# A change to a kernel

A Trainium2 kernel in raw Bass. Each change is traced through the code before it is run; then its result is given, and at the end why.

## The inputs

From the reference program:

~~~python
kernel_name = 'mk_recurrent_d1_jaxref_r8_7c90e2'
_drawn_inputs = setup_inputs
def setup_inputs(seed: int=0):
    np.random.seed(seed)
    _w = jnp.asarray
    def _L0_attn_setup():
        import jax, jax.numpy as jnp
        import numpy as np
        D_MODEL = 256
        NUM_HEADS = 16
        HEAD_DIM = D_MODEL // NUM_HEADS
        SCALE = HEAD_DIM ** (-0.5)
        ALPHA = 1.0
        key = jax.random.key(seed)
        ks = jax.random.split(key, 9)
        B, T = (2, 256)
        s = 0.02
        w = lambda k: jax.random.normal(k, (D_MODEL, D_MODEL), jnp.float32) * s
        b = lambda k: jax.random.normal(k, (D_MODEL,), jnp.float32) * s
        return {'x': jax.random.normal(ks[0], (B, T, D_MODEL), jnp.float32), 'q_w': w(ks[1]), 'q_b': b(ks[2]), 'k_w': w(ks[3]), 'k_b': b(ks[4]), 'v_w': w(ks[5]), 'v_b': b(ks[6]), 'o_w': w(ks[7]), 'o_b': b(ks[8])}
    _L0_attn_in = _L0_attn_setup()
    def _L0_ffn_setup():
        import jax, jax.numpy as jnp
        import numpy as np
        NUM_EXPERTS = 8
        HIDDEN = 256
        INTER = 256
        TOP_K = 2
        key = jax.random.key(seed)
        ks = jax.random.split(key, 7)
        hidden_states = jax.random.normal(ks[0], (4, 256, HIDDEN), dtype=jnp.float32)
        gate_w = jax.random.normal(ks[1], (HIDDEN, NUM_EXPERTS), dtype=jnp.float32) * 0.02
        fc1_w = jax.random.normal(ks[2], (NUM_EXPERTS, HIDDEN, INTER), dtype=jnp.float32) * 0.02
        fc1_b = jnp.zeros((NUM_EXPERTS, INTER), dtype=jnp.float32)
        fc2_w = jax.random.normal(ks[3], (NUM_EXPERTS, INTER, HIDDEN), dtype=jnp.float32) * 0.02
        fc2_b = jnp.zeros((NUM_EXPERTS, HIDDEN), dtype=jnp.float32)
        alpha = jax.random.normal(ks[4], (NUM_EXPERTS,), dtype=jnp.float32)
        return {'hidden_states': hidden_states, 'gate_w': gate_w, 'fc1_w': fc1_w, 'fc1_b': fc1_b, 'fc2_w': fc2_w, 'fc2_b': fc2_b, 'alpha': alpha}
    _L0_ffn_in = _L0_ffn_setup()
    _d = {'L0_attn_x': _L0_attn_in['x'], 'L0_attn_q_w': _L0_attn_in['q_w'], 'L0_attn_q_b': _L0_attn_in['q_b'], 'L0_attn_k_w': _L0_attn_in['k_w'], 'L0_attn_k_b': _L0_attn_in['k_b'], 'L0_attn_v_w': _L0_attn_in['v_w'], 'L0_attn_v_b': _L0_attn_in['v_b'], 'L0_attn_o_w': _L0_attn_in['o_w'], 'L0_attn_o_b': _L0_attn_in['o_b'], 'L0_ffn_gate_w': _L0_ffn_in['gate_w'], 'L0_ffn_fc1_w': _L0_ffn_in['fc1_w'], 'L0_ffn_fc1_b': _L0_ffn_in['fc1_b'], 'L0_ffn_fc2_w': _L0_ffn_in['fc2_w'], 'L0_ffn_fc2_b': _L0_ffn_in['fc2_b'], 'L0_ffn_alpha': _L0_ffn_in['alpha']}
    _x0 = _d['L0_attn_x']
    _d['L0_attn_x'] = jax.random.normal(jax.random.fold_in(jax.random.key(seed), 1), (4, 1024, 256), dtype=_x0.dtype)
    del _x0
    return _d
def setup_inputs(seed=0):
    import zlib
    import numpy as np
    out = dict(_drawn_inputs(seed))
    spreads = {'L0_ffn_fc1_b': (0.0, 0.8), 'L0_ffn_fc2_b': (0.0, 0.8)}
    factors = {'L0_attn_q_w': 8.0,
     'L0_attn_q_b': 8.0,
     'L0_attn_k_w': 8.0,
     'L0_attn_k_b': 8.0,
     'L0_attn_v_w': 8.0,
     'L0_attn_v_b': 8.0,
     'L0_attn_o_w': 8.0,
     'L0_attn_o_b': 8.0,
     'L0_ffn_gate_w': 8.0,
     'L0_ffn_fc1_w': 8.0,
     'L0_ffn_fc2_w': 8.0,
     'L0_ffn_alpha': 8.0}
    for name, (base, spread) in spreads.items():
        noise = np.random.default_rng([zlib.crc32(name.encode()), seed]).standard_normal(out[name].shape)
        drawn = base * np.exp(spread * noise) if base else spread * noise
        out[name] = jnp.asarray(drawn.astype(out[name].dtype))
    for name, factor in factors.items():
        out[name] = (out[name] * factor).astype(out[name].dtype)
    return out
~~~

## The kernel

This version passes the check below. Parts that the changes do not touch are left out, as marked.

~~~python
import concourse.bass as bass
from concourse import mybir
from contextlib import ExitStack
fp32 = mybir.dt.float32
bf16 = mybir.dt.bfloat16
i32 = mybir.dt.int32
ALU = mybir.AluOpType
ACT = mybir.ActivationFunctionType
AX = mybir.AxisListType
P = 128
B, T, D = 4, 1024, 256
W = D + 1
H, HD = 16, 16
E = 8
KT = D // P
TB = T // P
NT = B * TB
HQ = 4
NQ = B * H // HQ
# ... lines 20 to 22 left out
NEG = -3.0e38
BANK = 512
# ... lines 25 to 32 left out
for ib in range(TB):
    width = P * (ib + 1)
    if width > BANK:
        PIECES += [(ib, 0, h, 1, BANK) for h in range(HQ)]
        width -= BANK
    PIECES += [(ib, P * (ib + 1) - width, h, BANK // width, width) for h in range(0, HQ, BANK // width)]
NP = len(PIECES)
TYPES = [[[(0, h, 0)] for h in range(HQ)]]
for jb in range(1, TB // 2):
    TYPES.append([[(jb, h, 0), (TB - jb, h, T - P * jb)] for h in range(HQ)])
TYPES.append([[(TB // 2, h, 0), (TB // 2, h + 1, T // 2)] for h in range(0, HQ, 2)])
NTY = len(TYPES)
UNITS = [(k, n, parts) for k, units in enumerate(TYPES) for n, parts in enumerate(units)]
NU = 2 * len(UNITS)
LAST_OF_TYPE = [2 * sum(len(u) for u in TYPES[:k + 1]) for k in range(NTY)]
SLOT = {(k, u): HQ * (k % 2) + ((u + 2) % HQ if k == 0 else u) for k, u, _ in UNITS}
NSLOT = 2 * HQ
# ... lines 50 to 56 left out
PIECE_BANKS = SCORE_BANKS = 3
assert len(BATCH_AFTER) == len(ITEMS_BEFORE_BATCH) == NTY and len(ITEMS_AFTER) == NU
# ... lines 59 to 68 left out
def stream(ahead, more=2):
    items = [("piece", ahead, i) for i in range(AHEAD if ahead else 0, NP)]
    items += [("piece", ahead + 1, i) for i in range(AHEAD_OF_MAXIMA)] + [("maxima", ahead, 0)]
    items += [("piece", ahead + 1, i) for i in range(AHEAD_OF_MAXIMA, AHEAD)]
    return [item for item in items if item[1] <= more]
PRO = len(stream(0))
SKIP = 16
WIN = len(stream(1))
assert WIN % PIECE_BANKS == 0 and NU % SCORE_BANKS == 0 and WIN == sum(ITEMS_AFTER)
AUG = 3
ROUNDS = 4
FIRST_TAIL = 1 + AUG * ROUNDS
LAST_ITEM = PRO + 1 + WIN * (NQ - 2) + len(stream(1, more=1))
MOVE_FROM = 2
PADS_FROM = MOVE_FROM + 1
# ... lines 84 to 100 stand in the diff
assert CHUNKS * CT == TB
PLAIN = 1
HALF = CT // 2
WARMING = 16
FIRST_BANK = (6, 3)
ZERO_TILES = E
KEY_WEIGHTS = ("wk", "kb")
WEIGHTS = ("wq", "qb", "wv", "gate")
CONSTS = ("idb", "mask", "maskT")
LATE_CONSTS = ("num", "before", "alpha", "wo", "ob", "vb")
NCONST = len(CONSTS) + len(LATE_CONSTS) + 2 * AUG
DEEP = 4
DEEP_Y = 8
# ... lines 114 to 135 stand in the diff
    items = stream(1, more=NQ - 1 - q)
    return items[:COUNTS_AT] + [("counts", 0, 0)] + items[COUNTS_AT:] if q == 0 else items
def items_at(i, n):
    steps = 8 * CHUNKS * (B - PLAIN)
    at = 8 * i + n
    count = lambda k: max(0, -(-(k - SKIP) * PRO // (steps - SKIP)))
    return count(at + 1) - count(at)
def is_last(q):
    return isinstance(q, int) and q == NQ - 1
def in_turn(ahead, what):
    for m in range(AHEAD_OF_PRODUCT):
        ahead(m)
    for m in range(NT // 2):
        what(m)
        if m + AHEAD_OF_PRODUCT < NT // 2:
            ahead(m + AHEAD_OF_PRODUCT)
def attention_moe_kernel(nc, x, wqT, wkT, wvT, woT, qb, kb, vb, ob, gate, w1, b1, w2, b2, alpha,
# ... lines 153 to 156 left out
    with ctx:
# ... lines 158 to 161 left out
        k_parts = nc.dram_tensor("k_parts", [NSPLIT, NQ * QF, T], bf16).ap()
        q_parts = nc.dram_tensor("q_parts", [NSPLIT, NQ * QF, T], bf16).ap()
        xn_dram = nc.dram_tensor("xn_dram", [B * T, D], fp32).ap()
        a_dram = nc.dram_tensor("a_dram", [B * D, T], fp32).ap()
        sum_dram = nc.dram_tensor("sum_dram", [NQ * HQ, T], fp32).ap()
        inv_dram = nc.dram_tensor("inv_dram", [NQ * HQ, T], fp32).ap()
        xs_dram = nc.dram_tensor("xs_dram", [(SLOTS + E) * P, W], fp32).ap()
# ... lines 169 to 182 left out
        w1_sb = sb("w1_sb", [P, E * KT, D])
# ... lines 184 to 190 left out
        v_all = sb("v_all", [P, NQ, TB, QF])
# ... lines 192 to 194 left out
        tile_expert = sb("tile_expert", [P, SLOTS], i32)
        y_row_of = sb("y_row_of", [P, SLOTS], i32)
# ... lines 197 to 204 left out
        ARENA = 16 * 1024 + CH
        arena = sb("arena", [P, ARENA])
        at = [0]
        def cut(cols, dt=fp32):
            words = cols if dt == fp32 else cols // 2
            a = arena[:, at[0]:at[0] + words]
            at[0] += words
            assert at[0] <= ARENA
            return a if dt == fp32 else a.bitcast(dt)
        def cut_parts():
            return [cut(NSPLIT * BANK, bf16).rearrange("p (s t) -> p s t", s=NSPLIT) for _ in range(4)]
        parts = [cut_parts()]
        xnT = [cut(KT * BANK).rearrange("p (k t) -> p k t", k=KT) for _ in range(CHUNKS)]
        last_parts = at[0]
        parts += [cut_parts()]
        after_probs = at[0]
        xb = [cut(CT * D).rearrange("p (t d) -> p t d", d=D) for _ in range(CHUNKS)]
        xnb = [cut(CT * D).rearrange("p (t d) -> p t d", d=D) for _ in range(CHUNKS)]
        whole = [[cut(BANK) for _ in range(4)] for _ in range(CHUNKS)]
        at[0] = ARENA - 2 * E * D
        gat = [cut(NT * E).rearrange("p (t e) -> p t e", e=E) for _ in range(6)]
        counts = cut(2 * NT * E).rearrange("p (h t e) -> p h t e", h=2, e=E)
        ahead_in, of_tile = counts[:, 0, :, :], counts[:, 1, :, :]
        col = [cut(NT) for _ in range(8)]
        need = cut(E * NT).rearrange("p (e k) -> p e k", e=E)
        ahead = cut(E * E).rearrange("p (e f) -> p e f", e=E)
        full = cut(SLOTS * (E - 1)).rearrange("p (n e) -> p n e", e=E - 1)
        some = [cut(E) for _ in range(3)]
        pad_f, past = [cut(E) for _ in range(2)]
        expert_f = cut(SLOTS)
        picked_b = cut(NT * E, bf16).rearrange("p (t e) -> p t e", e=E)
        tiles, base, upto = some
        upto_tile = gat[5]
        slot_f = cut(NT * 2).rearrange("p (t k) -> p t k", k=2)
        at[0] = 0
        probs = [cut(T) for _ in range(NSLOT)]
        assert at[0] == after_probs and HQ * T <= last_parts
        oT = cut(T)
        ob_rows = oT[:, 0:D].bitcast(bf16).rearrange("p (h d) -> p h d", h=2)
        ob_rest = oT[:, D:2 * D]
        vb_wide = probs[NSLOT - 1][:, T - D:T]
        ob_parts = oT[:, 2 * D:2 * D + NSPLIT * D // 2].bitcast(bf16).rearrange("p (s d) -> p s d", s=NSPLIT)
        inverse = cut(KT * T).rearrange("p (k t) -> p k t", k=KT)
        x_move = cut(CH * W).rearrange("p (t d) -> p t d", d=W)
        assert at[0] <= ARENA - 2 * E * D
        at[0] = ARENA - 2 * E * D
        b1_sb = cut(E * D).rearrange("p (e n) -> p e n", e=E)
# ... lines 252 to 262 stand in the diff
        ya = cut_pairs(DEEP)
        assert at[0] <= NSLOT * T
        at[0] = NSLOT * T + T
        ya += cut_pairs(DEEP_Y - DEEP)
        assert at[0] <= ARENA
        at[0] = 0
        gsum = [cut(2 * D) for _ in range(DEEP)]
        so = [cut(2 * D) for _ in range(DEEP)]
        assert at[0] <= after_moe
        aug = sb("aug", [P, 2 * AUG, HQ, T], bf16)
        k_aug = [aug[:, n, :, :] for n in range(AUG)]
        q_aug = [aug[:, AUG + n, :, :] for n in range(AUG)]
# ... lines 275 to 277 left out
        v_q = [sb(f"v_q{n}", [P, TB, HQ, 2 * HD]) for n in range(AUG)]
        sums = sb("sums", [P, B, P])
        mxa = sb("mxa", [P, HQ, TB + TB // 2])
        mrest = sb("mrest", [P, HQ, TB])
        msplit = sb("msplit", [P, NSPLIT * TB * HQ], bf16)
        mT = sb("mT", [NSPLIT * TB * HQ, P], bf16)
# ... lines 284 to 290 left out
        def bank(n, k=1):
            return ps[:, n * BANK:(n + k) * BANK]
        def piece_bank(base, i):
            return bank(((base if isinstance(base, int) else PRO) + i) % PIECE_BANKS)
        def score_bank(q, i):
            return bank(i % 6) if is_last(q) else bank(PIECE_BANKS + i % SCORE_BANKS)
# ... lines 297 to 307 left out
        passed = sem("passed")
        gap_ready = sem("gap_ready"); gexp_ready = sem("gexp_ready")
        picked = sem("picked"); counts_out = sem("counts_out"); shares_ready = sem("shares_ready")
        route_step = sem("route_step"); summed = sem("summed"); bases_ready = sem("bases_ready"); routed = sem("routed")
# ... lines 312 to 314 left out
        moe_w_in = sem("moe_w_in")
        ones_set = sem("ones_set"); vq_ready = sem("vq_ready")
        aug_in = [sem(f"aug_in{n}") for n in range(AUG)]
        piece_done = sem("piece_done"); piece_used = sem("piece_used")
        m_split = sem("m_split"); mT_ready = sem("mT_ready"); m_in = sem("m_in")
        s_done = sem("s_done"); exp_done = sem("exp_done")
        pv_done = sem("pv_done"); o_out = sem("o_out")
        o_stored = sem("o_stored"); sums_in = sem("sums_in"); inverse_ready = sem("inverse_ready")
        inverse_out = sem("inverse_out"); inverse_in = sem("inverse_in"); a_normed = sem("a_normed")
        xg_in = [sem(f"xg_in{n}") for n in range(CH)]
        t1_done = sem("t1_done"); xgT_out = sem("xgT_out"); l1_done = sem("l1_done"); h_out = sem("h_out")
        g_done = sem("g_done"); w1_ready = sem("w1_ready"); l2_done = sem("l2_done")
        y_out = sem("y_out"); y_stored = [sem(f"y_stored{n}") for n in range(STEP)]
# ... lines 328 to 353 left out
        def _(sp):
            for c in range(CHUNKS):
                sp.sem_inc(parts_out[c], 16 * 4)
                sp.sem_inc(xn_out[c], 16)
            sp.sem_inc(o_stored, 16 * 2 * HQ)
            def load_x_chunk(b, c):
                sp.dma_start(xb[c], x_t[:, bass.ds(TB * b + CT * c, CT), :]).then_inc(x_in[c], 16)
# ... lines 361 to 363 left out
            sp.sem_inc(x_in[0], 16)
# ... lines 365 to 377 left out
            def store_normalised(i, b, c):
                sp.wait_ge(xn_ready, i + 1)
                sp.wait_ge(xn_half, 1)
                sp.dma_start(xn_t[:, bass.ds(TB * b + CT * c, CT), :], xnb[c]).then_inc(xn_out[c], 16)
# ... lines 382 to 424 left out
            def store_head(q, h):
                sp.wait_ge(o_out, q + 2)
                row = 2 * HD * h
                sp.dma_start(a_dram[bass.ds(QF * q + HD * h, HD), :], oT[row:row + HD, :]).then_inc(o_stored, 16)
# ... lines 429 to 436 left out
            def load_sums(lo, hi):
                sp.wait_ge(o_stored, 16 * 2 * HQ * (HQ * hi + 1))
# ... lines 439 to 442 left out
            def load_inverses(n, b, first, count):
                sp.wait_ge(inverse_out, 16 * n + 16)
                if b > 0:
                    sp.wait_ge(a_normed, b)
                per = P // HD
                for g in range(first, first + count):
                    row = inv_dram[KT * per * b + g:KT * per * b + g + 1, :]
                    sp.dma_start(inverse[HD * g:HD * (g + 1), :, :],
                                 bass.AP(row.tensor, row.offset, [[0, HD], [per * T, KT], [1, T]])
                                 ).then_inc(inverse_in, 16)
# ... lines 453 to 462 left out
            def window(q, n, also=lambda: None):
                if q + 2 < NQ:
                    for g in range(2 * len(K_PART)):
                        sp.wait_ge(s_done, NU * q + 1 + PACE * g // 2)
                        load_rows(q + 2, (n + 2) % AUG, g)
# ... lines 468 to 470 left out
                if q + 1 < NQ:
                    load_maxima(q + 1, (n + 1) % AUG)
            window(0, 0)
            per = E // ROUNDS
            for q in range(1, FIRST_TAIL):
                window(q, q % AUG)
                t, r = (q - 1) // AUG, (q - 1) % AUG
                if r < per:
                    e = per * t + r
                    for dst, src in ((w1_sb, w1), (w2_sb, w2)):
                        sp.dma_start(dst[:, e * KT:(e + 1) * KT, :],
                                     src[e, :, :].rearrange("(k p) n -> p k n", p=P)).then_inc(moe_w_in, 16)
                else:
                    sp.wait_ge(routed, 1)
                    sp.wait_ge(pads_ready, 1)
                    for dst, src in ((b1_sb, b1), (b2_sb, b2)):
                        sp.dma_start(dst[:, per * t:per * (t + 1), :],
                                     src[:, per * t:per * (t + 1), :]).then_inc(moe_w_in, 16)
            load_sums(0, B - 1)
            for q in range(FIRST_TAIL, NQ - 1):
                window(q, q % AUG)
            sp.wait_ge(scattered, 16 * 2 * NT)
            sp.wait_ge(xs_zero, 32 + 16 * E)
            def load_tile(n, j):
                sp.wait_ge(t1_done, n + 1)
                if n >= CH:
                    sp.wait_ge(row_taken, n - CH + 1)
                sp.dma_start(x_move[:, j, :], xs_dram[bass.ts(n, P), :]).then_inc(xg_in[j], 16)
            for j in range(CH):
                load_tile(j, j)
            window(NQ - 1, (NQ - 1) % AUG)
            store_inverses(0, 0, B - 1)
            sp.wait_ge(vq_ready, HQ * (B - 1) + 1)
            load_a(0)
            load_inverses(0, 0, 0, P // HD)
            load_a(1)
            load_a(2)
            def load_x_pair(m):
                sp.dma_start(x_all[:, bass.ts(m, 2), :], x_t[:, bass.ts(m, 2), :]).then_inc(x_all_in, 16)
            pairs = iter(range(NT // 2))
            for n in range(CH, SLOTS):
                load_tile(n, n % CH)
                if n in range(5, 9):
                    load_inverses(0, 1, 2 * (n - 5), 2)
                elif n in range(9, 13):
                    store_head(NQ - 1, n - 9)
                elif n == 14:
                    load_sums(B - 1, B)
                elif n == 15:
# ... lines 520 to 527 stand in the diff
                    if n == X_PAIRS_BESIDE[0]:
                        sp.wait_ge(s_done, NU * NQ + 1)
                    load_x_pair(next(pairs))
            def load_y(m, j):
                sp.dma_start(ya[j].rearrange("p t k d -> p t (k d)"), y_t[:, 2 * m:2 * m + 2, :]).then_inc(ya_in[j], 16)
            for j in range(STEP):
                sp.wait_ge(y_stored[j], 16 * len(range(j, SLOTS, STEP)))
# ... lines 535 to 546 left out
        def _(pool):
            pool.sem_inc(split_done, 8)
            nc.gpsimd.memset(zeros, 0.0).then_inc(zeros_set, 1)
            for n in range(AUG):
# ... lines 551 to 557 left out
            with pool.Fori(0, B) as b:
# ... lines 559 to 564 left out
            def next_v(q, n):
                pool.wait_ge(pv_done, NTY * q + 3)
                take_v(q + 1, (n + 1) % AUG)
# ... lines 568 to 576 left out
            pool.dma_start(xs_t[:, SLOTS - ZERO_TILES:SLOTS, 1:W], many_zeros(ZERO_TILES)).then_inc(xs_zero, 16)
            pool.dma_start(xs_t[:, SLOTS - ZERO_TILES:SLOTS, 0:1], spare[:, :, 0:1].bitcast(fp32),
# ... lines 579 to 600 left out
            pool.sem_inc(summed, 1)
# ... lines 602 to 615 left out
            pool.sem_inc(routed, 1)
            next_v(1, 1)
            def clear_pads(e, q):
# ... lines 619 to 623 left out
                nc.gpsimd.indirect_dma_start(
                    out=xs_dram, in_=blank[:, 0:W], in_offset=None,
                    out_offset=bass.IndirectOffsetOnAxis(ap=pad_slot[:, e:e + 1], axis=0)).then_inc(xs_zero, 16)
# ... lines 627 to 662 left out
            for n in range(SLOTS):
# ... lines 664 to 667 left out
                nc.gpsimd.indirect_dma_start(
                    out=y_dram, in_=ysb[n % STEP], in_offset=None,
                    out_offset=bass.IndirectOffsetOnAxis(ap=y_row_of[:, n:n + 1], axis=0)).then_inc(y_stored[n % STEP], 16)
        @block.scalar
        def _(act):
            act.sem_inc(proj_out, 2)
            act.sem_inc(exp_done, SCORE_BANKS)
            act.sem_inc(o_out, 1)
            act.sem_inc(xgT_out, 2)
# ... lines 677 to 679 left out
            def take_transposed(i, c, k):
                act.wait_ge(xpose_done, 2 * i + k + 3)
                nc.scalar.activation(xnT[c][:, k, :], bank(6), ACT.Copy).then_inc(xT_ready, 1)
# ... lines 683 to 694 left out
            def take_values(i, b, c, t):
# ... lines 696 to 698 left out
                nc.scalar.activation(logits[:, TB * b + CT * c + t, :], bank(7)[:, D:D + E], ACT.Copy).then_inc(v_out, 1)
            def chunk(b, c, more):
                i = CHUNKS * b + c
                act.wait_ge(parts_out[c], 64 * b + 64)
                for n, (side, m) in enumerate(SIDES):
# ... lines 704 to 708 left out
                    elif i > 0:
# ... lines 710 to 731 left out
            def evacuate(q):
                act.wait_ge(o_stored, 16 * 2 * HQ * (q + 1))
                act.wait_ge(pv_done, NTY * q + NTY + 3)
                nc.scalar.activation(oT, bank(6, 2), ACT.Copy).then_inc(o_out, 1)
            def window(q, first=False):
                for i in range(NU):
# ... lines 738 to 741 left out
                    if k == 0 and i == 0:
                        act.wait_ge(pv_done, NTY * q + 1)
                    elif k == 0 and SLOT[k, u] == 0 and i % 2 == 0:
                        act.wait_ge(pv_done, NTY * q + 3)
                    elif k > 1 and u == 0 and i % 2 == 0:
                        act.wait_ge(pv_done, NTY * q + k + 2)
                    act.wait_ge(s_done, NU * q + i + 2)
                    nc.scalar.activation(probs[SLOT[k, u]][:, half], score_bank(q, i), ACT.Exp).then_inc(exp_done, 1)
                    if i == EVACUATE and 0 < q < NQ - 1:
# ... lines 751 to 755 left out
            for q in range(1, NQ):
                window(q)
            nc.scalar.activation(std[:, :], veps[:, :], ACT.Gelu)
            def x_evacuate(n, j):
                act.wait_ge(t1_done, n + 1 + CH)
                nc.scalar.activation(xgT[j % CH], bank(j % 2)[:, 0:D], ACT.Copy).then_inc(xgT_out, 1)
            def gelu(n, j):
                act.wait_ge(h_out, n + 3)
# ... lines 764 to 776 stand in the diff
                act.wait_ge(ya_in[m % DEEP_Y], 16 * (m // DEEP_Y) + 16)
                if m >= DEEP:
                    act.wait_ge(sg_done, m - DEEP + 1)
                for i in range(2):
                    ins = nc.scalar.activation(gsum[j][:, i * D:(i + 1) * D], ya[m % DEEP_Y][:, i, 0, :], ACT.Identity,
                                               scale=weight[:, 2 * m + i, 0:1])
# ... lines 783 to 788 left out
        def _(dve):
            dve.sem_inc(piece_used, PIECE_BANKS)
            dve.sem_inc(h_out, 2)
            dve.sem_inc(y_out, 2)
            def statistics(i, b, c):
                dve.wait_ge(x_in[c], 16 * b + 16)
                if not isinstance(i, int) or i >= CHUNKS:
# ... lines 796 to 802 left out
                dve.sem_inc(passed, 1)
# ... lines 804 to 814 left out
            def rest(i, c, n):
# ... lines 816 to 818 left out
                nc.vector.scalar_tensor_tensor(whole[c][n], bank(4 + n % 2), (kbs_sb, qb_sb)[side][:, m:m + 1],
# ... lines 820 to 830 left out
            mparts = [msplit[:, s * TB * HQ:(s + 1) * TB * HQ].rearrange("p (h t) -> p h t", t=TB)
                      for s in range(NSPLIT)]
            def reduce_piece(s, banks, piece):
# ... lines 834 to 837 left out
                if masked_by_vector(piece):
                    if lo > 0:
                        low = HQ + h // heads - (h + heads - 1)
                        dve.wait_ge(piece_used, s - low + PIECE_BANKS + 1)
                    for head in range(heads):
                        row = banks[:, head * width:(head + 1) * width]
                        begin = mxa[:, h + head, TB // 2 + ib:TB // 2 + ib + 1] if lo > 0 else NEG
# ... lines 845 to 847 left out
                    ins.then_inc(piece_used, 1)
                else:
                    nc.vector.tensor_reduce(mxa[:, h:h + heads, col_], src, AX.X, ALU.max).then_inc(piece_used, 1)
            def split_maxima(q, s):
                dve.wait_ge(piece_used, s + PIECE_BANKS + 1)
# ... lines 853 to 859 left out
            def take_maxima(q, s, banks):
# ... lines 861 to 863 left out
                nc.vector.tensor_copy(mT[:, :], banks.bitcast(bf16)[0:NSPLIT * TB * HQ, 0:P]).then_inc(mT_ready, 1)
                dve.wait_ge(mT_ready, q + 1)
                dve.sem_inc(piece_used, 1)
            def invert_sums(b):
                nc.vector.reciprocal(sums[:, b, :], sums[:, b, :]).then_inc(inverse_ready, 1)
            def take_counts(s, banks):
# ... lines 870 to 872 left out
                dve.sem_inc(piece_used, 1)
            def follow_item(q, base, i, item):
                what, d, piece = item
# ... lines 876 to 897 left out
            nc.vector.tensor_copy(xnT[0][:, 1, :], bank(FIRST_BANK[1])).then_inc(xT_ready, 1)
# ... lines 899 to 948 left out
            def place_bases():
# ... lines 950 to 967 left out
                after(nc.vector.tensor_reduce(base, ahead, AX.X, ALU.add))
                yield
                settled()
                after(nc.vector.tensor_tensor(upto, base, tiles, ALU.add))
                nc.vector.tensor_scalar(base, base, float(P), None, ALU.mult).then_inc(bases_ready, 1)
            def place_tiles():
                settled()
                dve.wait_ge(bases_ready, 1)
                after(nc.vector.tensor_tensor(full, spread(tile_index, E - 1), over(upto[:, 0:E - 1], SLOTS),
                                              ALU.is_ge))
                yield
                settled()
                after(nc.vector.tensor_reduce(expert_f, full, AX.X, ALU.add))
                yield
                settled()
                nc.vector.tensor_copy(tile_expert[:, :], expert_f)
                row = y_row_f[:, 0:1]
                rows_of_all = bass.AP(row.tensor, row.offset, [list(row.ap[0]), [0, E]])
                after(nc.vector.tensor_tensor(pad_f, base, upto_tile[:, NT - 1, :], ALU.add))
                yield
                settled()
                after(nc.vector.scalar_tensor_tensor(pad_f, rows_of_all, 0.5, pad_f, ALU.mult, ALU.add))
                yield
                settled()
                after(nc.vector.tensor_scalar(upto, upto, float(P), None, ALU.mult))
                yield
                settled()
                after(nc.vector.tensor_tensor(upto, pad_f, upto, ALU.is_ge))
                yield
                settled()
                after(nc.vector.tensor_scalar(past, e_index, float(P), float(SLOTS * P), ALU.mult, ALU.add))
                yield
                settled()
                after(nc.vector.scalar_tensor_tensor(past, rows_of_all, 0.5, past, ALU.mult, ALU.add))
                yield
                settled()
                after(nc.vector.tensor_tensor(past, past, upto, ALU.mult))
                yield
                settled()
                after(nc.vector.tensor_tensor(pad_f, pad_f, past, ALU.max))
                yield
                settled()
                nc.vector.tensor_copy(pad_slot[:, :], pad_f).then_inc(pads_ready, 1)
            def follow(q, beside=iter(()), begin=0, every=1):
                for i, item in enumerate(items_of(q)):
                    if i >= begin and (i - begin) % every == 0:
                        next(beside, None)
# ... lines 1015 to 1018 left out
            for q in range(3, NQ - 1):
                follow(q)
            def evacuate(q):
                dve.wait_ge(o_stored, 16 * 2 * HQ * (q + 1))
                dve.wait_ge(pv_done, NTY * q + NTY + 3)
                nc.vector.tensor_copy(oT, bank(6, 2)).then_inc(o_out, 1)
            evacuate(NQ - 2)
# ... lines 1026 to 1034 stand in the diff
                dve.wait_ge(l1_done, n + 1)
                nc.vector.tensor_tensor(hid[j % CH], bank(2 + j % 2)[:, 0:D], b1_sb[:, e, :], ALU.add).then_inc(h_out, 1)
            def split_output_bias():
# ... lines 1038 to 1076 stand in the diff
                for i in range(2):
                    part = gsum[j][:, i * D:(i + 1) * D]
                    ins = nc.vector.scalar_tensor_tensor(part, ya[m % DEEP_Y][:, i, 1, :], weight[:, 2 * m + i, 1:2],
                                                         part, ALU.mult, ALU.add)
                ins.then_inc(gsum_done, 1)
            def product(m):
# ... lines 1083 to 1087 left out
                nc.vector.tensor_tensor(so[j], bank(j), gsum[j], ALU.mult).then_inc(sg_done, 1)
# ... lines 1089 to 1102 left out
        def _(pe):
            pe.sem_inc(xpose_done, 2)
            pe.sem_inc(s_done, 1)
            pe.sem_inc(pv_done, 3)
            pe.sem_inc(t1_done, CH)
            def transposes(i, c, k):
# ... lines 1109 to 1113 left out
                for t in range(CT):
                    ins = nc.tensor.transpose(bank(6 if i > 0 else FIRST_BANK[k])[:, t * P:(t + 1) * P], xnb[c][:, t, k * P:(k + 1) * P], idf[:, :])
                ins.then_inc(xpose_done, 1)
            def project(i, c, n):
# ... lines 1118 to 1120 left out
                for k in range(KT):
                    ins = nc.tensor.matmul(bank(4 + n % 2), (wk_sb, wq_sb)[side][:, k, m * P:(m + 1) * P],
                                           xnT[c][:, k, :], start=(k == 0), stop=(k == KT - 1))
                ins.then_inc(proj_done, 1)
            def values(i, c, t):
                pe.wait_ge(v_out, 4 * i + t)
                for k in range(KT):
                    ins = nc.tensor.matmul(bank(7)[:, 0:D + E], xnT[c][:, k, t * P:(t + 1) * P], wvg_sb[:, k, :],
# ... lines 1129 to 1152 left out
            def send_piece(n, s, banks, piece):
                ib, lo, h0, heads, width = PIECES[piece]
                pe.wait_ge(piece_used, s + 1)
# ... lines 1156 to 1163 left out
            def send_maxima(q, s, banks):
                pe.wait_ge(m_split, q + 1)
                pe.wait_ge(piece_used, s + 1)
                nc.tensor.transpose(banks.bitcast(bf16)[0:NSPLIT * TB * HQ, 0:P], msplit[:, :],
                                    idb[:, :]).then_inc(piece_done, 1)
            def send_counts(s, banks):
                pe.wait_ge(picked, 1)
                pe.wait_ge(piece_used, s + 1)
# ... lines 1172 to 1175 left out
            def send(q, n, s, banks, item):
                what, d, piece = item
# ... lines 1178 to 1181 left out
                else:
                    if piece == 0:
                        pe.wait_ge(aug_in[(n + d) % AUG], 192 * ((q + d) // AUG) + 192)
                    send_piece((n + d) % AUG, s, banks, piece)
            def half_unit(q, n, i):
                k, u, unit = UNITS[i // 2]
                begin, end = i % 2 * BANK, (i % 2 + 1) * BANK
# ... lines 1189 to 1192 left out
                elif i == 0:
                    pe.wait_ge(piece_used, LAST_ITEM + PIECE_BANKS)
# ... lines 1195 to 1205 left out
            def group_outputs(n, k, jb, c):
                lo, hi = max(P * jb, c * BANK), (c + 1) * BANK
                last = jb == (TB // 2 - 1 if c == 0 else TB // 2)
                for u, unit in enumerate(TYPES[k]):
# ... lines 1210 to 1216 left out
            def send_batch(q, n, k):
                if k == 0:
                    pe.wait_ge(vq_ready, q + 1)
                    pe.wait_ge(o_out, q + 1)
                pe.wait_ge(exp_done, NU * q + LAST_OF_TYPE[k] + SCORE_BANKS)
                for jb in sorted({part[0] for unit in TYPES[k] for part in unit}):
                    for c in range(2):
                        if P * jb < (c + 1) * BANK:
                            ins = group_outputs(n, k, jb, c)
                ins.then_inc(pv_done, 1)
            def window(q, n, base, items, first=False):
                sent = 0
                def send_items(count):
                    nonlocal sent
                    for _ in range(count):
                        held = q == NQ - 2 and i < MAXIMA_STEP and sent < len(items) and items[sent][0] == "maxima"
# ... lines 1233 to 1237 left out
                for i in range(NU):
# ... lines 1239 to 1245 left out
                    if b > 0:
                        send_batch(q, n, b - 1)
                    elif not first:
                        send_batch(q - 1, (n - 1) % AUG, NTY - 1)
# ... lines 1250 to 1252 left out
            def next_items(i):
                def after_step(n):
                    for _ in range(items_at(i, n)):
                        s, item = next(ahead_of_windows)
                        send(0, 0, s, piece_bank(s, 0), item)
                return after_step
            for b in range(PLAIN, B):
                for c in range(CHUNKS):
                    chunk(b, c, (B - b) * CHUNKS - c - 1, next_items(CHUNKS * (b - PLAIN) + c))
            pe.wait_ge(ones_set, AUG)
# ... lines 1263 to 1274 stand in the diff
                ins.then_inc(t1_done, 1)
            chosen = {}
            def second_expert(n, j):
                chosen[2] = pe.value_load(tile_expert[0:1, bass.ds(n, 1)], min_val=0, max_val=E - 1)
            def hidden(n, j):
                pe.wait_ge(xgT_out, n + 3)
                pe.wait_ge(w1_ready, n + 1)
                pe.wait_ge(h_out, n + 1)
                for m in range(KT):
                    for k in range(KT):
                        ins = nc.tensor.matmul(bank(2 + j % 2)[:, m * P:(m + 1) * P],
                                               w1_now[j % 2][:, k, m * P:(m + 1) * P], xgT[j % CH][:, k * P:(k + 1) * P],
                                               start=(k == 0), stop=(k == KT - 1))
# ... lines 1288 to 1300 stand in the diff
                                               start=(k == 0), stop=(k == KT - 1))
                    ins.then_inc(vb_done, 1)
                pe.wait_ge(g_done, n + 1)
                pe.wait_ge(y_out, n + 1)
                for k in range(KT):
# ... lines 1306 to 1312 stand in the diff
                t, j = m // PAIRS, m % PAIRS
                pe.wait_ge(a_normed, t + 1)
                if m >= DEEP:
                    pe.wait_ge(sg_done, m - DEEP + 1)
                nc.tensor.matmul(bank(j), before_sb[:, P:2 * P], ob_rows.rearrange("p h d -> p (h d)"),
                                 start=True, stop=False)
                for i in range(2):
                    for k in range(KT):
                        tokens = slice((2 * j + i) * P, (2 * j + i + 1) * P)
                        ins = nc.tensor.matmul(bank(j)[:, i * D:(i + 1) * D], a_all[:, t, k, tokens],
                                               wo_sb[:, k, :], start=False, stop=(i == 1 and k == KT - 1))
                ins.then_inc(s_proj, 1)
def kernel(**inputs):
# ... lines 1326 to 1339 left out
    heads = lambda a: np.ascontiguousarray(np.broadcast_to(a[:, None, :], (a.shape[0], HQ, T))).astype(bf)
    low = np.tril(np.ones((P, P), bool))
    ahead = np.tril(np.ones((E, E)), -1).reshape(-1)
    shape_numbers = np.concatenate([np.arange(E), P * np.arange(NT), ahead, np.arange(SLOTS)])
# ... lines 1344 to 1383 left out
~~~

## The check

Each version is built for the chip and then run in the instruction-level simulator with its race detector on. The run must end, and the outputs must be finite and agree with the reference within bounds. A version can fail by a data race, a semaphore race, a deadlock, NaN or inf, wrong values, a read of memory that it has not written, or a refusal by the build. The simulator fills memory that was never written with NaN and refuses most reads of bytes that still belong to an earlier tile.

## Change 1, to the kernel above

~~~diff
--- before.py
+++ after.py
@@ -84,17 +84,16 @@
 PADS_STEP = 31
 SLOTS = (2 * B * T + E * (P - 1)) // P
 CH = 4
+EARLY = 2
 INVERT_BESIDE = 12
 SPLIT_BESIDE = 15
 TURN_BIAS = 1
 STEP = 2 * CH
-STRAIGHT = 3 * STEP
-LOOP_END = (SLOTS - 1) // STEP
 MOVES = [NT * r // (FIRST_TAIL - MOVE_FROM) for r in range(FIRST_TAIL - MOVE_FROM + 1)]
 assert max(b - a for a, b in zip(MOVES, MOVES[1:])) <= CH
 PIECE = 2 * P
 A_PIECES = KT * T // PIECE
-NORMALISE_BESIDE = {tile + n: (b, n) for b, tile in ((1, 12), (2, 28), (3, 50)) for n in range(A_PIECES)}
+NORMALISE_BESIDE = {tile + n: (b, n) for b, tile in ((1, 12), (2, 31), (3, 50)) for n in range(A_PIECES)}
 X_PAIRS_BESIDE = range(25, SLOTS, 3)
 CT = BANK // P
 CHUNKS = 2
@@ -114,22 +113,11 @@
 PAIRS = TB // 2
 assert DEEP == PAIRS
 AHEAD_OF_PRODUCT = 2
-def rnd_of(n, j):
-    return n // CH if isinstance(n, int) else LOOP_ROUND[0] * (STEP // CH) + j // CH
-LOOP_ROUND = [None]
-def skewed(eng, stages):
-    def straight(tiles):
-        for n in tiles:
-            for what, ahead in stages:
-                if 0 <= n + ahead < SLOTS:
-                    what(n + ahead, n + ahead)
-    straight(range(-CH, STRAIGHT))
-    with eng.Fori(STRAIGHT // STEP, LOOP_END) as t:
-        LOOP_ROUND[0] = t
-        for j in range(STEP):
-            for what, ahead in stages:
-                what(STEP * t + j + ahead, j + ahead)
-    straight(range(LOOP_END * STEP, SLOTS))
+def skewed(stages, begin):
+    for n in range(begin, SLOTS):
+        for what, ahead in stages:
+            if 0 <= n + ahead < SLOTS:
+                what(n + ahead, (n + ahead) % STEP)
 def first_item(q):
     return PRO + WIN * q + (q > 0)
 def items_of(q):
@@ -252,11 +240,13 @@
         b2_sb = cut(E * D).rearrange("p (e n) -> p e n", e=E)
         at[0] = 0
         xg = [x_move[:, j, 1:W] for j in range(CH)]
+        at[0] = len(TYPES[-1]) * T
         xgT = [cut(D) for _ in range(CH)]
+        w1_now = [cut(KT * D).rearrange("p (k n) -> p k n", k=KT) for _ in range(2)]
+        assert at[0] <= HQ * T
         hid = [cut(D) for _ in range(CH)]
-        w1_now = [cut(KT * D).rearrange("p (k n) -> p k n", k=KT) for _ in range(2)]
         ysb = [cut(D) for _ in range(STEP)]
-        assert at[0] <= NSLOT * T
+        assert at[0] <= NSLOT * T - D
         at[0] = after_moe = DEEP * 4 * D
         def cut_pairs(n):
             return [cut(4 * D).rearrange("p (t k d) -> p t k d", t=2, k=2) for _ in range(n)]
@@ -520,8 +510,8 @@
                     load_a(B - 1)
                 elif n == 20:
                     store_inverses(1, B - 1, B)
-                elif n in range(26, 30):
-                    load_inverses(0, 2, 2 * (n - 26), 2)
+                elif n in range(30, 34):
+                    load_inverses(0, 2, 2 * (n - 30), 2)
                 elif n in range(46, 50):
                     load_inverses(1, B - 1, 2 * (n - 46), 2)
                 if n in X_PAIRS_BESIDE:
@@ -764,13 +754,17 @@
                 nc.scalar.activation(hid[j % CH], hid[j % CH], ACT.Gelu).then_inc(g_done, 1)
             def take_weights(n, j):
                 e = act.value_load(tile_expert[0:1, bass.ds(n, 1)], min_val=0, max_val=E - 1)
-                if not isinstance(n, int) or n >= 2:
-                    act.wait_ge(l1_done, n - 1)
-                    act.sem_inc(passed, 1)
+                act.wait_ge(w1_ready, n)
+                act.wait_ge(l1_done, n - 1)
                 nc.scalar.activation(w1_now[j % 2], w1_sb[:, bass.ds(e * KT, KT), :], ACT.Copy).then_inc(w1_ready, 1)
-            act.wait_ge(piece_used, LAST_ITEM + PIECE_BANKS)
             act.wait_ge(moe_w_in, 16 * 2 * AUG * ROUNDS)
-            skewed(act, ((x_evacuate, 3), (gelu, 2), (take_weights, 4)))
+            act.wait_ge(xgT_out, EARLY + 2)
+            x_evacuate(2, 2)
+            take_weights(2, 2)
+            gelu(0, 0)
+            gelu(1, 1)
+            take_weights(3, 3)
+            skewed(((x_evacuate, 3), (gelu, 2), (take_weights, 4)), 0)
             nc.scalar.activation(std[:, :], veps[:, :], ACT.Silu)
             def scale_first(m):
                 j = m % DEEP
@@ -1026,9 +1020,21 @@
             dve.wait_ge(sums_in, 16)
             for b in range(B - 1):
                 invert_sums(b)
+            def take_first_weights(n):
+                e = dve.value_load(tile_expert[0:1, bass.ds(n, 1)], min_val=0, max_val=E - 1)
+                nc.vector.tensor_copy(w1_now[n], w1_sb[:, bass.ds(e * KT, KT), :]).then_inc(w1_ready, 1)
+            def x_evacuate_first(n):
+                dve.wait_ge(t1_done, n + 1 + CH)
+                nc.vector.tensor_copy(xgT[n], bank(n)[:, 0:D]).then_inc(xgT_out, 1)
+            dve.wait_ge(moe_w_in, 16 * 2 * AUG * ROUNDS)
+            dve.wait_ge(pv_done, NTY * (NQ - 1) + 3 + 3)
+            for n in range(EARLY):
+                take_first_weights(n)
+            for n in range(EARLY):
+                x_evacuate_first(n)
             evacuate(NQ - 1)
             def take_row(n, j):
-                dve.wait_ge(xg_in[j % CH], 16 * rnd_of(n, j) + 16)
+                dve.wait_ge(xg_in[j % CH], 16 * (n // CH) + 16)
                 nc.vector.tensor_copy(y_row_of[:, bass.ds(n, 1)], x_move[:, j % CH, 0:1].bitcast(i32)).then_inc(row_taken, 1)
             def h_evacuate(n, j):
                 e = dve.value_load(tile_expert[0:1, bass.ds(n, 1)], min_val=0, max_val=E - 1)
@@ -1038,39 +1044,44 @@
                 dve.wait_ge(o_stored, 16 * 2 * HQ * (NQ + 1))
                 dve.wait_ge(vb_done, 1)
                 nc.vector.tensor_tensor(ob_sb[:, :], ob_sb[:, :], bank(5)[:, 0:D], ALU.add).then_inc(ob_step, 1)
+                yield
                 nc.vector.memset(ob_rows, 0.0).then_inc(ob_step, 1)
+                yield
                 dve.wait_ge(ob_step, 2)
                 nc.vector.tensor_copy(ob_parts[:, 0, :], ob_sb[:, :]).then_inc(ob_step, 1)
+                yield
                 dve.wait_ge(ob_step, 3)
                 nc.vector.tensor_tensor(ob_rest, ob_sb[:, :], ob_parts[:, 0, :], ALU.subtract).then_inc(ob_step, 1)
+                yield
                 dve.wait_ge(ob_step, 4)
                 nc.vector.tensor_copy(ob_parts[:, 1, :], ob_rest).then_inc(ob_step, 1)
+                yield
                 dve.wait_ge(ob_step, 5)
                 nc.vector.tensor_tensor(ob_parts[:, 2, :], ob_rest, ob_parts[:, 1, :], ALU.subtract).then_inc(ob_step, 1)
+                yield
                 dve.wait_ge(ob_step, 6)
                 for s in range(NSPLIT):
                     row = slice(32 * s, 32 * s + 1)
                     nc.vector.tensor_copy(ob_rows[row, :, :], over(ob_parts[row, s, :], 2)).then_inc(ob_split, 1)
+                    yield
             def y_evacuate(n, j):
-                if isinstance(n, int) and n == INVERT_BESIDE:
+                if n == INVERT_BESIDE:
                     dve.wait_ge(sums_in, 32)
                     invert_sums(B - 1)
-                if isinstance(n, int) and n == TURN_BIAS + 2:
+                if n == TURN_BIAS + 2:
                     dve.wait_ge(vb_turned, 1)
                     nc.vector.tensor_copy(vb_wide, bank(4)[:, 0:D]).then_inc(vb_out, 1)
-                if isinstance(n, int) and n == SPLIT_BESIDE:
-                    split_output_bias()
                 e = dve.value_load(tile_expert[0:1, bass.ds(n, 1)], min_val=0, max_val=E - 1)
                 dve.wait_ge(l2_done, n + 1)
-                if not isinstance(n, int):
-                    dve.wait_ge(y_stored[j % STEP], 16 * LOOP_ROUND[0])
-                elif n >= STEP:
+                if n >= STEP:
                     dve.wait_ge(y_stored[j % STEP], 16 * (n // STEP))
                 nc.vector.tensor_tensor(ysb[j % STEP], bank(6 + j % 2)[:, 0:D], b2_sb[:, e, :], ALU.add).then_inc(y_out, 1)
+                if n >= SPLIT_BESIDE:
+                    next(splitting, None)
             dve.wait_ge(pv_done, NTY * NQ + 3)
-            dve.wait_ge(moe_w_in, 16 * 2 * AUG * ROUNDS)
             dve.wait_ge(routed, 1)
-            skewed(dve, ((take_row, 3), (h_evacuate, 2), (y_evacuate, 0)))
+            splitting = split_output_bias()
+            skewed(((take_row, 3), (h_evacuate, 2), (y_evacuate, 0)), -CH)
             def add_second(m):
                 j = m % DEEP
                 dve.wait_ge(y_scaled, m + 1)
@@ -1263,12 +1274,8 @@
             pe.wait_ge(proj_out, 4 * CHUNKS * B + 2)
             for q in range(NQ):
                 window(q, q % AUG, first_item(q), items_of(q), first=q == 0)
-            send_batch(NQ - 1, (NQ - 1) % AUG, NTY - 1)
-            pe.wait_ge(piece_used, LAST_ITEM + PIECE_BANKS)
-            pe.wait_ge(moe_w_in, 16 * 2 * AUG * ROUNDS)
-            pe.wait_ge(routed, 1)
             def x_transpose(n, j):
-                pe.wait_ge(xg_in[j % CH], 16 * rnd_of(n, j) + 16)
+                pe.wait_ge(xg_in[j % CH], 16 * (n // CH) + 16)
                 for k in range(KT):
                     ins = nc.tensor.transpose(bank(j % 2)[:, k * P:(k + 1) * P], xg[j % CH][:, k * P:(k + 1) * P],
                                               idf[:, :])
@@ -1288,13 +1295,13 @@
                 ins.then_inc(l1_done, 1)
             def expert_out(n, j):
                 e = chosen[2]
-                if isinstance(n, int) and n == 0:
+                if n == 0:
                     pe.wait_ge(o_out, NQ + 1)
-                if isinstance(n, int) and n == TURN_BIAS:
+                if n == TURN_BIAS:
                     for k in range(KT):
                         ins = nc.tensor.transpose(bank(4)[:, k * P:(k + 1) * P], vb_sb[:, k * P:(k + 1) * P], idf[:, :])
                     ins.then_inc(vb_turned, 1)
-                if isinstance(n, int) and n == TURN_BIAS + 4:
+                if n == TURN_BIAS + 4:
                     pe.wait_ge(vb_out, 1)
                     for k in range(KT):
                         ins = nc.tensor.matmul(bank(5)[:, 0:D], vb_wide[:, k * P:(k + 1) * P], wo_sb[:, k, :],
@@ -1306,7 +1313,15 @@
                     ins = nc.tensor.matmul(bank(6 + j % 2)[:, 0:D], hid[j % CH][:, k * P:(k + 1) * P],
                                            w2_sb[:, e * KT + k, :], start=(k == 0), stop=(k == KT - 1))
                 ins.then_inc(l2_done, 1)
-            skewed(pe, ((x_transpose, 3), (hidden, 2), (second_expert, 0), (expert_out, 0)))
+            for n in range(EARLY):
+                x_transpose(n, n)
+            send_batch(NQ - 1, (NQ - 1) % AUG, NTY - 1)
+            pe.wait_ge(moe_w_in, 16 * 2 * AUG * ROUNDS)
+            pe.wait_ge(routed, 1)
+            hidden(0, 0)
+            x_transpose(2, 2)
+            hidden(1, 1)
+            skewed(((x_transpose, 3), (hidden, 2), (second_expert, 0), (expert_out, 0)), 0)
             pe.wait_ge(y_out, SLOTS + 2)
             pe.wait_ge(ob_split, NSPLIT)
             for m in range(NT // 2):
~~~

### Trace

1. The diff, in order.
- Constants: `EARLY = 2` arrives; `STRAIGHT` and `LOOP_END` go; `NORMALISE_BESIDE` for b=2 moves from tile 28 to 31.
- `skewed` becomes a plain unrolled Python loop; `rnd_of` and `LOOP_ROUND` go.
- Arena: `xgT` and `w1_now` move into [2*T, 4*T); `hid` and `ysb` follow.
- SP: `load_inverses(0, 2, ..)` moves from n=26..29 to n=30..33.
- ACT: new waits, the prologue for tiles 0 to 3, `take_weights` waits `w1_ready`, and the `passed` increment and `piece_used` wait go.
- DVE: takes the first two weights and transposed tiles; the bias split becomes a generator.
- PE: transposes 0 and 1 go ahead of the last `send_batch`; `hidden(0)` and `hidden(1)` come after it.

2. Sizes. `SLOTS = (8192 + 1016)//128 = 71`. `TYPES` holds 4,4,4,4,2 units, so NTY=5 and NU=36. `LAST_OF_TYPE` is 8,16,24,32,36. `SLOT`: type 0 uses slots 2,3,0,1; type 1 uses 4..7; type 2 uses 0..3; type 3 uses 4..7; type 4 uses 0,1.

3. Arena in words. `xgT` is 2048..3072, `w1_now` 3072..4096, and `HQ*T = 4096`, so the first assert holds exactly. `hid` is 4096..5120 and `ysb` 5120..7168, against a limit of 7936. `vb_wide` starts at 7936 and stays clear.

4. Does the DVE write `w1_now` (slot 3) or `xgT` (slot 2) while PE still reads probabilities? The DVE waits `pv_done >= 5*15+3+3 = 81`. `pv_done` begins at 3 and gets one per batch, so 81 is batch k=2 of q=15, the last reader of slots 2 and 3. Batch 3 reads slots 4..7, and batch 4 reads slots 0 and 1. The EXP writes to slots 2 and 3 precede batch 2, which waited on `exp_done`. Closed.

5. Do `x_transpose(0,0)` and `(1,1)` overwrite live scores in banks 0 and 1? In the last window `score_bank` is `bank(i % 6)`, so the last users are i=30 and i=31; i=32..35 use banks 2..5. The window has already sent batch 3 (b=4 sends b-1), which waits `exp_done >= 540+32+3`. With three initial counts that covers EXP i<=31. Banks 0 and 1 are free, and ACT may still be reading banks 2..5, which are other banks. The line `pe.wait_ge(exp_done, NU * q + LAST_OF_TYPE[k] + SCORE_BANKS)` closes it.

6. The removed PE wait on `piece_used`: the last window still carries `pe.wait_ge(piece_used, LAST_ITEM + PIECE_BANKS)` at i == 0. `items_of(15)` is `stream(1, more=0)`, which is empty, so no piece comes later.

7. Inputs to the early transposes: `xg_in[j] >= 16`, from `load_tile(j, j)`, issued by SP before its window(NQ-1) with `t1_done` starting at CH=4. Tile 4 overwrites buffer 0 only after `t1_done >= 5` and `row_taken >= 1`. Sound.

8. Bank reuse among transposes. `hidden(0)` waits `xgT_out >= 3`, with 2 initial, so tile 0 is evacuated before `x_transpose(2,2)` takes bank 0. `hidden(1)` waits 4 before `x_transpose(3)` takes bank 1. In a middle trip, n=20, `x_transpose(23)` needs bank 1 free of tile 21; `hidden(21)` of the previous trip waited for 24, which counts tile 21. At the end, `x_transpose(70)` is issued at n=67 after `hidden(68)`, which counts evacuation 68.

9. Can increments from two engines meet the wrong wait? `xgT_out` gets 3 and 4 from DVE; ACT adds only after `act.wait_ge(xgT_out, EARLY + 2)`, i.e. 4. `w1_ready` gets 1 and 2 from DVE; ACT's `take_weights(2)` waits `w1_ready >= 2`. The DVE queue is strict FIFO per the Trainium skill's PSUM page. Each threshold has one possible producer.

10. `w1_now` reuse: `take_weights(2)` overwrites buffer 0 after `l1_done >= 1` (hidden 0); `take_weights(3)` after 2; `take_weights(4)` after 3; `take_weights(70)` after 69, which is `hidden(68)`. `xgT[0]` is rewritten by tile 4 after `t1_done >= 9`, and that transpose follows `hidden(1)` in PE order, where the TensorE page has matmuls completing in program order.

11. A cycle at the start? PE: transposes 0 and 1, batch 4, `hidden(0)`, transpose 2, `hidden(1)`. DVE: both weights, both evacuations, then `evacuate(15)` at `pv_done >= 83`; none needs a later PE step. ACT: tile 2 needs `t1_done >= 7`; weights 2 need `l1_done >= 1`; `gelu(0)` needs `h_out >= 3`, from the DVE at n=-2 after `hidden(0)`; `gelu(1)` likewise; weights 3 need `hidden(1)`. Then PE trip 0: transpose 3, `hidden(2)` needing `w1_ready >= 3`, `xgT_out >= 5`, `h_out >= 3`; `expert_out(0)` needs `o_out >= 17`, given by `evacuate(15)`. It advances.

12. Visibility of weights and expert numbers. `moe_w_in >= 384` covers all 24 loads. SP issues the b1/b2 loads only after `pads_ready`, which the DVE posts after writing `tile_expert`. So value loads on DVE, ACT and PE come after the write. `hidden(0)` writes bank 2, whose EXP i=32 was waited for by batch 4. `hid` and `ysb`, slots 4..6, are first written after `pv_done >= 83`.

13. Static `skewed`: ACT and PE start at 0 with tiles 0,1 (and ACT gelu 0,1, weights up to 3) already done; the DVE starts at -4 and takes rows 0.., `h_evacuate` 0.., `y_evacuate` 0... No tile is skipped or doubled: x stage 3.., hidden 2.., gelu 2.., weights 4... `j = n % 8` keeps all parities. `y_stored >= 16*(n//8)` matches the eight buffers: n=70 waits 128, eight earlier scatters in buffer 6.

14. Inverses for b=2. SP at n=30 waits `a_normed >= 2`, batch 1 being normalised beside tiles 12..19. Normalising b=2 begins at tile 31 while loads finish at n=33. SP's tile 33 needs transpose 29 and row 29; the DVE then needs at most `y_stored` of tile 17 or so. Pool at tile 31 does not hold them. Loads at 46..49 need `a_normed >= 3`, finished beside tile 38. The body of the normaliser is left out; no cycle appears in the printed lines.

15. Bias generator: add at n=15, memset 16, then 17..20, rows from 21 onward, `ob_step` reaching 6 at n=20. `vb_done` comes from PE at n=5 and bank 5 is not reused meanwhile. 71 tiles exhaust it, so PE's `ob_split` wait is met.

16. Tail overlap: `gsum` is 0..2048, `so` 2048..4096 over `xgT` and `w1_now`, whose last reader precedes `y_out >= SLOTS + 2`. `ya[0..3]` at 4096..8192 is loaded after every `y_stored`. Sound.

17. The unrolled form makes more `value_load` calls; nothing printed gives a register limit. The riskiest new access is the DVE's write into slots 2 and 3 beside the last batches, closed by `dve.wait_ge(pv_done, NTY * (NQ - 1) + 3 + 3)`; next is the early transposes into banks 0 and 1, closed by batch 3's `exp_done` wait. The forecast is a pass.

Verdict before the run: it passes the check (chance of passing: 86 in 100).

### Result

The version passed the check. It also gave the right result on a Trainium2 chip.

## Why change 1 passed

A near version failed with a semaphore race:

~~~text
SemaphoreRace: Activation (I-3795) increments semaphore 174:xgT_out from 4 to 5 and is not ordered after PE (I-15328)'s wait for it >= 4, which can be met by DVE (I-7695) (incremented it to 4) and also by this update: on hardware the wait may pass after either.
~~~

From that version to this one:

~~~diff
--- before.py
+++ after.py
@@ -759,4 +759,5 @@
                 nc.scalar.activation(w1_now[j % 2], w1_sb[:, bass.ds(e * KT, KT), :], ACT.Copy).then_inc(w1_ready, 1)
             act.wait_ge(moe_w_in, 16 * 2 * AUG * ROUNDS)
+            act.wait_ge(xgT_out, EARLY + 2)
             x_evacuate(2, 2)
             take_weights(2, 2)
~~~

The place most likely to break is the shared counter `xgT_out`. It starts at 2. The DVE raises it to 3 and 4 in `x_evacuate_first`, and the ACT engine raises it to 5 in `x_evacuate(2, 2)`. PE's `hidden(1, 1)` waits for 4 and then reads `xgT[1]`, which the DVE writes.

The near version lacks one line, `act.wait_ge(xgT_out, EARLY + 2)`. There ACT waits only for `t1_done` at 7, and `x_transpose(2, 2)` stands before `hidden(1, 1)` on PE. `hidden(0, 0)` orders only the count of 3. ACT could therefore supply the fourth count while the DVE still copies tile 1, and PE would read an unfinished `xgT[1]`.

The message gives this ambiguity: Activation's 4 to 5 is not ordered after PE's wait for at least 4, and either engine can meet it. That the wait is the one in `hidden(1, 1)` follows from `n + 3`; the message prints only instruction ids.

With the line, ACT increments only after both DVE increments, so nothing but the DVE can supply 3 and 4. `act.wait_ge(w1_ready, n)` does the same for the weights: at n = 2 it holds ACT until the DVE has posted both.

The trace in hindsight. The forecast was right. Step 9 decided it: it asks whether increments of two engines can meet one wait, and closes that with the same line that the near version lacks. Recounted: `xgT_out` 2, 3, 4, then 5; `pv_done` 81 and 83; `exp_done` 575; `moe_w_in` 384; `w1_now` ending at 4096 words. Step 5 relies on the window sending batch 3, whose surrounding lines are partly left out, and step 14 names the left-out normaliser. Step 17 leaves a register limit for the extra `value_load` calls open; the passing build and the chip result settle that doubt. Step 17 ranks the slot writes and early transposes as riskiest, while the near version's run shows the shared counter is the fragile place.

To carry over. When the first increments of a semaphore move to a second engine, check for each wait whether the other engine's next increment could supply the awaited count early. Look for a wait that holds that engine until the first engine's increments are all in, or for an order that puts its increment after the wait in question.
